# A change to a kernel

A Trainium2 kernel in raw Bass. Each change is traced through the code before it is run; then its result is given, and at the end why.

## The inputs

From the reference program:

~~~python
kernel_name = 'mk_xattn_seq_d4_seqx_r4_2c7aa2'
~~~

The reference program's inputs, by name, type and shape:

~~~text
x: float32 [4, 1024, 256]
ctx_2048: float32 [4, 154, 512]
mask_S_fk1: float32 [1024]
mask_S_fk0: float32 [1024]
L0_xattn_Wq: float32 [256, 1024]
L0_xattn_Wk: float32 [512, 1024]
L0_xattn_Wv: float32 [512, 1024]
L0_xattn_Wo: float32 [1024, 256]
L0_xattn_bo: float32 [256]
L0_xattn_token_indices_A: int32 [2]
L0_xattn_token_indices_B: int32 [2]
L1_xattn_wq: float32 [256, 256]
L1_xattn_wk: float32 [512, 64]
L1_xattn_wv: float32 [512, 64]
L1_xattn_wo: float32 [256, 256]
L1_xattn_norm_w: float32 [256]
L2_xattn_Wq: float32 [256, 1024]
L2_xattn_Wk: float32 [512, 1024]
L2_xattn_Wv: float32 [512, 1024]
L2_xattn_Wo: float32 [1024, 256]
L2_xattn_bo: float32 [256]
L2_xattn_token_indices_A: int32 [2]
L2_xattn_token_indices_B: int32 [2]
L3_xattn_wq: float32 [256, 256]
L3_xattn_wk: float32 [512, 64]
L3_xattn_wv: float32 [512, 64]
L3_xattn_wo: float32 [256, 256]
L3_xattn_norm_w: float32 [256]
~~~

## The kernel

This version passes the check below. Parts that the changes do not touch are left out, as marked.

~~~python
from contextlib import ExitStack
import concourse.bass as bass
from concourse import mybir
F32 = mybir.dt.float32
F32R = mybir.dt.float32r
BF16 = mybir.dt.bfloat16
I32 = mybir.dt.int32
ALU = mybir.AluOpType
ACT = mybir.ActivationFunctionType
AX_X = mybir.AxisListType.X
P = 128
B, S, C = 4, 1024, 256
KEYS, CT = 154, 512
REST = KEYS - P
H = 16
DW, DN = 64, 16
KVN = 4
TOK = 512
KC, KCT = C // P, CT // P
ALLK = B * KEYS
WI = H * DW
EPS = 1e-5
SUPPRESS = 20.0
ROW_M = 32
STEPS = 16
def split3(lhs_hi, lhs_lo, rhs_hi, rhs_lo):
    return ((lhs_hi, rhs_hi), (lhs_hi, rhs_lo), (lhs_lo, rhs_hi))
def scratch_tensors(nc):
    def d(name, shape, dt):
        return nc.dram_tensor("scratch_" + name, shape, dt).ap()
    return dict(
        stream=d("stream", (B, 2, P, KC, TOK), F32),
        maskrows=d("maskrows", (2, 6, TOK), BF16),
        keyrows=d("keyrows", (2, 6, KEYS), BF16),
        wq_hi=d("wq_hi", (2, P, KC, WI), F32), wq_lo=d("wq_lo", (2, P, KC, WI), F32),
        wo_hi=d("wo_hi", (2, P, H // 2, C), F32), wo_lo=d("wo_lo", (2, P, H // 2, C), F32),
        nq_hi=d("nq_hi", (2, P, KC, C), F32), nq_lo=d("nq_lo", (2, P, KC, C), F32),
        no_hi=d("no_hi", (2, P, KC, C), F32), no_lo=d("no_lo", (2, P, KC, C), F32),
# ... lines 39 to 45 stand in the diff
    )
def prepare(nc, ins, dr):
    ctx = ExitStack()
    with ctx:
        def sb(name, shape, dt=F32):
            return ctx.enter_context(nc.sbuf_tensor(name, shape, dt))
        def sem(name):
            return ctx.enter_context(nc.semaphore(name))
        ident = sb("p_ident", [P, P])
        tokens_in = sb("p_tokens_in", [P, 2, 4, C])
        tokens_t = sb("p_tokens_t", [P, 2, KC, TOK])
        ctx_in = sb("p_ctx_in", [P, 5, CT])
        ctx_hi = sb("p_ctx_hi", [P, KCT, ALLK], F32R)
        ctx_lo = sb("p_ctx_lo", [P, KCT, ALLK], F32R)
        SETS, OUTS = 4, 4
        raw = sb("p_raw", [P, SETS * 2048])
        hi = sb("p_hi", [P, SETS * 2048], F32R)
        lo = sb("p_lo", [P, SETS * 2048], F32R)
        normw = sb("p_normw", [P, KC])
        kout_hi = sb("p_kout_hi", [P, OUTS, ALLK], F32R)
        kout_hib = sb("p_kout_hib", [P, OUTS, ALLK], BF16)
        kout_lob = sb("p_kout_lob", [P, OUTS, ALLK], BF16)
        vout = sb("p_vout", [P, OUTS, 512])
# ... lines 69 to 78 left out
        ps = ctx.enter_context(nc.psum_tensor("p_ps", [P, 8, 512], F32))
# ... lines 80 to 95 left out
        s_st = [sem(f"p_product_stored{i}") for i in range(OUTS)]
# ... lines 97 to 103 left out
        def weight_pieces(p):
            wq, wk, wv, wo = ins[f"L{2 * p}_xattn_Wq"], ins[f"L{2 * p}_xattn_Wk"], ins[f"L{2 * p}_xattn_Wv"], ins[f"L{2 * p}_xattn_Wo"]
            nq, nk, nv, no = (ins[f"L{2 * p + 1}_xattn_{w}"] for w in ("wq", "wk", "wv", "wo"))
# ... lines 107 to 121 left out
        for i, (p, name, src, st) in enumerate(pieces):
            if name in ("wk0", "wk1"):
                jobs += [(i, "k", 4 * int(name[2]) + m) for m in range(4)]
            elif name == "nk":
                jobs += [(i, "nk", 0)]
# ... lines 127 to 130 left out
        last_job = {i: max(n for n, j in enumerate(jobs) if j[0] == i) for i in range(len(pieces)) if used(i)}
        def wait_piece_free(eng, i):
# ... lines 133 to 137 left out
            else:
                stored = sum(not used(k) for k in range(j))
                eng.wait_ge(s_wst[stored % 4], 32 * (stored // 4 + 1))
        def store_job(sp, n):
            i, kind, what = jobs[n]
            p, stored = pieces[i][0], s_st[n % OUTS]
# ... lines 144 to 154 stand in the diff
                cols = slice(half * 512, half * 512 + 512)
                to = dr["wv"][p, t, :, cols] if t < B else dr["wv_rest"][p, :, cols]
                sp.dma_start(to, vout[0:P if t < B else B * REST, n % OUTS, :]).then_inc(stored, 64)
            else:
                to = dr["nv"][p, what] if what < B else dr["nv_rest"][p]
                sp.dma_start(to, nvout[0:P if what < B else B * REST, n % OUTS]).then_inc(stored, 64)
        rows_ready = []
        @block.vector
        def _(dve):
            for k in range(KCT):
                dve.wait_ge(s_ct, k + 1)
                for half, (a, z) in enumerate(((0, 512), (512, ALLK))):
                    bank = (k % 2) * 2 + half
                    nc.vector.tensor_copy(ctx_hi[:, k, a:z], ps[:, bank, 0:z - a]).then_inc(s_cs, 1)
                dve.wait_ge(s_cs, 4 * k + 2)
                for half, (a, z) in enumerate(((0, 512), (512, ALLK))):
                    bank = (k % 2) * 2 + half
                    nc.vector.tensor_tensor(ctx_lo[:, k, a:z], ps[:, bank, 0:z - a], ctx_hi[:, k, a:z], ALU.subtract).then_inc(s_cs, 1)
# ... lines 173 to 191 left out
            def make_key_numbers():
# ... lines 193 to 195 left out
                link(nc.vector.tensor_scalar(idxf[:, 1, :], idxf[:, 0, :], 0.0, float(KEYS), ALU.is_lt, ALU.mult))
# ... lines 197 to 206 left out
            def take_product(n, i, kind, what):
                dve.wait_ge(s_mm, n + 1)
                if n >= OUTS:
                    dve.wait_ge(s_st[n % OUTS], 64 * (n // OUTS))
                bank = 2 * (n % 3)
                if kind in ("k", "nk"):
                    m = P if kind == "k" else KVN * DN
                    parts = [(ps[0:m, bank + half, 0:z - a], a, z) for half, (a, z) in enumerate(((0, 512), (512, ALLK)))]
                    for src, a, z in parts:
                        nc.vector.tensor_copy(kout_hi[0:m, n % OUTS, a:z], src)
                        last = nc.vector.tensor_copy(kout_hib[0:m, n % OUTS, a:z], src)
# ... lines 218 to 225 stand in the diff
                else:
                    dve.wait_ge(s_ones, 1)
                    m = P if what < B else B * REST
                    src = ps[0:m, bank, 0:KVN * DN].rearrange("p (v g d) -> p v g d", g=2, d=DN)
                    dst = nvout[0:m, n % OUTS].rearrange("p (v g) d -> p v g d", g=2)
                    for g in range(2):
                        last = nc.vector.tensor_copy(dst[:, :, g, g * DN:g * DN + DN], src[:, :, g, :])
                last.then_inc(s_ev, 1)
            for i in range(len(pieces)):
                if i < NX:
                    take_stream(i)
                for n, job in enumerate(jobs):
# ... lines 238 to 249 left out
        def _(sp):
            def load_piece(i):
                if i >= SETS:
                    sp.wait_ge(s_lo, i - SETS + 1)
                p, name, src, st = pieces[i]
                sp.dma_start(view(raw, i), src).then_inc(s_w[i % SETS], 16)
# ... lines 256 to 259 left out
            with nc.allow_non_contiguous_dma(reason="columns of norm weights"):
                sp.dma_start(ctx_in[:, 0:B, :], ins["ctx_2048"][:, 0:P].rearrange("b p d -> p b d")).then_inc(s_c, 16)
                for b in range(B):
                    sp.dma_start(ctx_in[b * REST:(b + 1) * REST, B, :], ins["ctx_2048"][b, P:KEYS]).then_inc(s_c, 16)
# ... lines 264 to 275 left out
                for p in range(2):
                    for a, name in enumerate("AB"):
                        at = 4 * p + 2 * a
                        sp.dma_start(idx[:, at:at + 2], ins[f"L{2 * p}_xattn_token_indices_{name}"].rearrange("(a n) -> a n", a=1)).then_inc(s_small, 16)
# ... lines 280 to 291 left out
                for t in range(2):
                    sp.dma_start(dr["maskrows"][t:t + 1].rearrange("o (a r) n -> o a r n", a=2),
                                 mpart[:, :, :, t * TOK:(t + 1) * TOK]).then_inc(s_rowst, 16)
# ... lines 295 to 298 left out
                for h in range(OUTS):
                    sp.wait_ge(s_st[h], 64 * len(range(h, len(jobs), OUTS)))
        @block.scalar
        def _(act):
            for i, (p, name, src, st) in enumerate(pieces):
                act.wait_ge(s_w[i % SETS], 16 * (i // SETS + 1))
                wait_piece_free(act, i)
                if name == "nq":
                    act.wait_ge(s_nw, 16 * (p + 1))
                    for k in range(KC):
                        nc.scalar.activation(view(raw, i)[:, k], view(raw, i)[:, k], ACT.Copy,
                                             scale=normw[:, k:k + 1]).then_inc(s_evh, 1)
                    act.wait_ge(s_evh, KC * (p + 1))
                nc.scalar.activation(view(hi, i), view(raw, i), ACT.Copy).then_inc(s_hi, 1)
                if st is not None:
                    act.wait_ge(s_lo, i + 1)
                    stored = s_wst[sum(not used(k) for k in range(i)) % 4]
                    act.dma_start(st[0], view(hi, i).bitcast(F32)).then_inc(stored, 16)
                    act.dma_start(st[1], view(lo, i).bitcast(F32)).then_inc(stored, 16)
# ... lines 318 to 320 left out
        def _(pool):
# ... lines 322 to 326 left out
            nc.gpsimd.iota(keyno[:], pattern=[[1, KEYS]], base=0, channel_multiplier=0).then_inc(s_ones, 1)
            for i, (p, name, src, st) in enumerate(pieces):
                pool.wait_ge(s_hi, i + 1)
                wait_piece_free(pool, i)
                nc.gpsimd.tensor_tensor(view(lo, i), view(raw, i), view(hi, i), ALU.subtract).then_inc(s_lo, 1)
        @block.tensor
        def _(pe):
# ... lines 334 to 351 left out
            def make_product(n, i, kind, what):
# ... lines 353 to 357 left out
                if kind in ("k", "nk"):
                    cols = slice((what % 4) * P, (what % 4) * P + P) if kind == "k" else slice(0, KVN * DN)
# ... lines 360 to 388 left out
def wide(n):
    return (n // 4) % 2 == 0
def block_of(n, j):
    return j ^ (n % 2)
def half_of(n):
    return HALF[n // 4]
def slot(n):
    return n % 2 if wide(n) else (n % 4) // 2
# ... lines 397 to 456 left out
        what, n, k = (entry.split() + ["0"])[:3]
# ... lines 458 to 463 left out
    return n if what in CHUNK_KEYS else n // 4
# ... lines 465 to 486 left out
class Signal:
    def __init__(self, sem, kinds, times=1, only=range(STEPS)):
        self.sem, self.times = sem, times
        self.number, self.value, made = {}, {}, 0
        for r in ROUNDS:
            for what, n, k, turn in WINDOW:
                if what in kinds and n in only and present(r + turn, what, n):
                    made += times
                    self.value[(r + turn, what, n, k)] = made
        for what, n, k, turn in WINDOW:
            if what in kinds:
                self.number[(what, n, k)] = len(self.number)
    def after(self, w, *key):
        return self.value.get((w, *key), 0)
def wait(eng, sem, value):
    if value > 0:
        eng.wait_ge(sem, value)
GENERAL = [(*x, m) for x in WINDOW if x[0] in ("query", "max", "turn", "output", "square", "rate")
           for m in range(KC if x[0] == "output" else 1)]
assert len(GENERAL) % GB == 0
BANK = {(*use[:3], use[4]): i % GB for i, use in enumerate(GENERAL)}
def run_layers(nc, ins, dr):
    ctx = ExitStack()
    with ctx:
        def sb(name, shape, dt=F32):
            return ctx.enter_context(nc.sbuf_tensor(name, shape, dt))
        def sem(name):
            return ctx.enter_context(nc.semaphore(name))
        def signal(name, *kinds, times=1):
            return Signal(sem(name), kinds, times)
        x = sb("x", [P, 2, KC, TOK])
        wq = [sb(f"wq_{a}", [P, KC, WI], F32R) for a in ("hi", "lo")]
        wo = [sb(f"wo_{a}", [P, H // 2, C], F32R) for a in ("hi", "lo")]
        nq = [sb(f"nq_{a}", [P, KC, C], F32R) for a in ("hi", "lo")]
# ... lines 521 to 536 stand in the diff
        wide_sums = sb("wide_sums", [P, TOK])
        spread_sums, inv = sb("spread_sums", [P, TOK // 8]), sb("inv", [P, TOK // 8])
        inv_b, inv_n = sb("inv_b", [P, 2, TOK]), sb("inv_n", [P, 2, TOK])
        a_hi, a_lo = sb("a_hi", [P, 2, TOK], F32R), sb("a_lo", [P, 2, TOK], F32R)
        tops = sb("tops", [P, 2, 4, 4], BF16)
        meansq, rate, power = sb("meansq", [P, 4]), sb("rate", [P, 4]), sb("power", [P, 4])
        ident, ident_bf, ones = sb("ident", [P, P]), sb("ident_bf", [P, P], BF16), sb("ones", [P, 1])
        sel, sel_rest = sb("sel", [P, 4, 32]), sb("sel_rest", [P, 4, 32])
        general = ctx.enter_context(nc.psum_tensor("general", [P, GB, 512], F32))
# ... lines 546 to 555 stand in the diff
        ident_ready = sem("ident_ready")
        masks_loaded = sem("masks_loaded")
        wide_query_loaded, key_rows_loaded, wide_out_loaded = sem("wide_query_loaded"), sem("key_rows_loaded"), sem("wide_out_loaded")
        bias_loaded = sem("bias_loaded")
# ... lines 560 to 565 left out
        inv_loaded = [Signal(sem("wide_inv_loaded"), ("scale",), 32, (0, 2)), Signal(sem("narrow_inv_loaded"), ("scale",), 16 * 8, (1, 3))]
        pe_query, pe_max, pe_turn = signal("pe_query", "query"), signal("pe_max", "max"), signal("pe_turn", "turn")
        pe_score, pe_value = signal("pe_score", "rest", "score"), signal("pe_value", "value")
        pe_output, pe_square, pe_rate = signal("pe_output", "output", times=KC), signal("pe_square", "square"), signal("pe_rate", "rate")
        act_split, act_query, act_exp = signal("act_split", "split", "rate"), signal("act_query", "query"), signal("act_exp", "rest", "score")
# ... lines 571 to 576 stand in the diff
        dve_square, dve_rate = signal("dve_square", "square"), signal("dve_rate", "rate")
        pool_split, pool_rate = signal("pool_split", "split", "rate"), signal("pool_rate", "square")
        pool_parts = Signal(sem("pool_parts"), ("scale",), only=(1, 3))
        pool_scale, dve_low = signal("pool_scale", "scale"), signal("dve_low", "low")
        reader = {"query": dve_query, "max": dve_max, "turn": act_turn, "output": dve_output,
# ... lines 582 to 590 left out
        def last_query(w, c):
            before_w, before = back_chunk(w, c)
            return (before_w, "query", 4 * before + 3, 1) if before % 2 == 0 else (before_w, "query", 4 * before + 2, 0)
# ... lines 594 to 596 left out
        def _(sp):
            def load_wide_query(p, at, to):
                for i, a in enumerate(("hi", "lo")):
                    sp.dma_start(wq[i][:, :, at:to].bitcast(F32), dr["wq_" + a][p, :, :, at:to]).then_inc(wide_query_loaded, 16)
            def load_key_rows(p):
                for par in range(2):
# ... lines 603 to 606 left out
                    sp.dma_start(every(w_aux), rows[:, None, 0:P].to_broadcast([6, 8, P])).then_inc(key_rows_loaded, 16)
                    sp.dma_start(every(w_top), rows[:, None, :].to_broadcast([6, 8, KEYS])).then_inc(key_rows_loaded, 16)
                for j in range(4):
                    a = 64 * (1 - j % 2)
                    rests = w_aux_rest[a:a + 6].rearrange("p (g j) k -> p g j k", j=4)
                    sp.dma_start(rests[:, :, j, 0:REST],
                                 dr["keyrows"][p][:, None, P:KEYS].to_broadcast([6, 4, REST])).then_inc(key_rows_loaded, 16)
# ... lines 614 to 616 left out
            def load_wide_out(p, at, to):
                for i, a in enumerate(("hi", "lo")):
                    sp.dma_start(wo[i][:, at:to].bitcast(F32), dr["wo_" + a][p, :, at:to]).then_inc(wide_out_loaded, 16)
# ... lines 620 to 622 left out
            def load_narrow_out(p):
                for i, a in enumerate(("hi", "lo")):
                    for j in range(4):
                        src = dr["no_" + a][p].rearrange("(v j i) k n -> v j i k n", j=4, i=DN)
                        for v in range(2):
                            at = 32 * block_of(v, j) + DN * v
                            sp.dma_start(no[i][at:at + DN].bitcast(F32), src[v, j]).then_inc(narrow_out_loaded, 16)
            def cols(src, b):
                return src[..., bass.ds(b * P, P)], src[..., bass.ds(b * REST + B * P, REST)]
            def load_wide_keys(p, b, part):
                def go(dst, src, loaded=wkeys_loaded):
                    sp.dma_start(dst, src).then_inc(loaded, 16)
                def every(buf, par):
                    return buf.rearrange("p (h two) k -> p h two k", two=2)[:, :, par, :]
                if part == 0:
                    for par in range(2):
                        rows = slice(64 * par, 64 * par + 64)
                        main, rest = cols(dr["wk_hib"][p, rows], b)
                        go(every(w_top[rows], par)[:, :, 0:P], main, wtops_loaded)
                        go(every(w_top[rows], par)[:, :, P:KEYS], rest, wtops_loaded)
                elif part < 3:
                    par = part - 1
                    rows = slice(64 * par, 64 * par + 64)
                    main, _ = cols(dr["wk_hi"][p, rows], b)
                    rest = dr["wk_rest"][p, rows][..., bass.ds(b * REST, REST)]
                    for half in range(2):
                        to = slice(64 * half, 64 * half + 64)
                        go(every(w_pair[to], par).bitcast(F32), main)
                        go(every(w_rest[to], par)[:, :, 0:REST], rest)
                    main, _ = cols(dr["wk_lob"][p, rows], b)
                    go(every(w_aux[rows], par), main)
                else:
                    go(w_val[:], dr["wv"][p, bass.ds(b, 1)].rearrange("o p n -> p (o n)"))
                    for j in range(4):
                        dst = w_val_rest[32 * j:32 * j + REST].rearrange("p (g d) -> p g d", d=DW)
                        src = dr["wv_rest"][p, bass.ds(b * REST, REST)].rearrange("p (g j d) -> p g j d", j=4, d=DW)
                        go(dst, src[:, :, j, :])
            def load_narrow_keys(p, b, j):
                def go(dst, src):
                    sp.dma_start(dst, src).then_inc(nkeys_loaded, 16)
                def by_unit(src, w):
# ... lines 664 to 680 stand in the diff
                if j == 0:
                    go(n_val[:], dr["nv"][p, bass.ds(b, 1)].rearrange("o p g d -> p (o g) d"))
            def load_x(t, b):
                sp.dma_start(x[:, t], dr["stream"][bass.ds(b, 1), t].rearrange("o p k n -> p (o k) n")).then_inc(x_loaded[t], 16)
            def load_early(t, b):
                sp.dma_start(xn[:], dr["stream"][bass.ds(b, 1), t].rearrange("o p k n -> p (o k) n")).then_inc(early_loaded.sem, 16)
            def load_masks():
                for t in range(2):
                    for par in range(2):
                        a = 64 * (1 - par)
                        sp.dma_start(q_aux[a:a + 6, t].rearrange("p s (j two) n -> p (s j) two n", two=2)[:, :, par, :],
                                     dr["maskrows"][t][:, None, :].to_broadcast([6, 4, TOK])).then_inc(masks_loaded, 16)
# ... lines 693 to 697 left out
            def by_part(rows):
                return rows.rearrange("r (a n) -> (r a) n", n=TOK // 8)
            def spread_inverses(c, batch):
                rows = dr["inverses"][c % 2]
                for h in range(2):
                    if c % 2 == 0:
                        dst = inv_b[64 * h:64 * h + 64, :, :]
                        src = rows.rearrange("(h i g) n -> g h i n", h=2, i=2)[batch:batch + 1, 1 - h]
                        sp.dma_start(dst, src.to_broadcast([64, 2, TOK])).then_inc(inv_loaded[0].sem, 16)
                    else:
                        for j in range(4):
                            at = 32 * j + DN * h
                            src = rows[4 * j + 2 * batch + h:4 * j + 2 * batch + h + 1]
                            sp.dma_start(inv_n[at:at + DN, h, :], src.to_broadcast([DN, TOK])).then_inc(inv_loaded[1].sem, 16)
            def one_round(r):
                for what, c, k, turn in WINDOW:
# ... lines 714 to 717 left out
                    if what == "sums":
# ... lines 719 to 721 left out
                        else:
                            wait(sp, act_keep.sem, act_keep.after(w, "value", 4 * c + 3, 1))
                            at = place(chunk_tile(c, 0))
                            for v in range(2):
                                sp.dma_start(dr["sums"].rearrange("(j g v) n -> j g v n", g=2, v=2)[:, :, v, :],
                                             kept[DN * (1 - v):P:32, at + v:at + 4:2, :]).then_inc(sums_stored.sem, 16)
# ... lines 728 to 731 left out
                    elif what == "inverse":
                        wait(sp, dve_invert.sem, dve_invert.after(w, what, c, 0))
                        before_w, before = (w, c - 2) if c > 1 else (w - 1, c + 2)
                        wait(sp, pool_scale.sem, pool_scale.after(before_w, "scale", before, OUT_BATCHES[before] - 1))
# ... lines 736 to 738 left out
                    elif what == "scale" and k + 1 < OUT_BATCHES[c]:
                        wait(sp, pool_scale.sem, pool_scale.after(w, what, c, k))
# ... lines 741 to 761 left out
                    elif what == "early" and (w, c) != (0, 0):
# ... lines 763 to 765 left out
                        wait(sp, pool_split.sem, pool_split.after(before_w, *key))
# ... lines 767 to 781 left out
            sp.wait_ge(rows_cleared, ROWS_CLEARED)
# ... lines 783 to 785 left out
            sp.wait_ge(cleared, CLEARED)
# ... lines 787 to 794 left out
            for part in range(KVN):
                load_narrow_keys(0, 0, part)
# ... lines 797 to 799 left out
        def _(act):
            def do(it, what, n, k):
                if what == "split":
                    wait(act, early_loaded.sem, early_loaded.after(it, what, n, k))
                    wait(act, pe_query.sem, pe_query.after(*last_query(it, n)))
                    nc.scalar.activation(x_hi[:], xn[:], ACT.Copy).then_inc(act_split.sem, 1)
                elif what == "squares":
# ... lines 807 to 809 left out
                    wait(act, pool_split.sem, pool_split.after(before_w, "split", before, 0))
                    nc.scalar.activation(xn[:], x[:, HALF[n]], ACT.Square).then_inc(act_square.sem, 1)
                elif what == "rate":
                    wait(act, dve_rate.sem, dve_rate.after(it, what, n, k))
                    wait(act, pe_query.sem, pe_query.after(*last_query(it, n)))
                    nc.scalar.activation(x_hi[:], xn[:], ACT.Copy).then_inc(act_split.sem, 1)
                elif what == "query":
# ... lines 817 to 824 stand in the diff
                    before_w, before = back_step(it, n, 3 if what == "rest" else 1)
                    wait(act, pe_value.sem, pe_value.after(before_w, "value", before, 1))
                    if what == "rest":
                        dst = probs_rest[:, n % 4, :]
                    else:
                        dst = probs[:, k, :]
                    scale = (DW if wide(n) else DN) ** -0.5
                    nc.scalar.activation(dst, score_ps[:, number % 2, :], ACT.Exp, scale=scale).then_inc(act_exp.sem, 1)
                elif what == "turn":
                    if (it, n) == (0, 0):
# ... lines 835 to 844 stand in the diff
                        return
                    wait(act, pe_value.sem, pe_value.after(it, what, n, k))
                    for tile in (first_tile(n), first_tile(n) + 1) if wide(n) else (first_tile(n) - 1, first_tile(n)):
                        old, ago = (n // 4 - 2) % 4, int(n < 8)
                        i = (tile - chunk_tile(n // 4, 0)) // 2
                        wait(act, dve_low.sem, dve_low.after(it - ago, "low", old, i))
                        wait(act, act_norm.sem, act_norm.after(it - ago, "norm", old, i))
                        nc.scalar.activation(kept[:, place(tile), :], out_ps[:, tile % 2, :], ACT.Copy).then_inc(act_keep.sem, 1)
                elif what == "sums":
                    if n % 2 == 0:
                        wait(act, pe_value.sem, pe_value.after(it, "value", 4 * n + 3, 1))
                        wait(act, sums_stored.sem, sums_stored.after(it - (n == 0), what, 2 - n, 0))
                        nc.scalar.activation(wide_sums[:], sum_ps[:], ACT.Copy).then_inc(act_sums.sem, 1)
                elif what == "norm":
                    wait(act, pool_scale.sem, pool_scale.after(it, "scale", n, k))
                    before_w, before = (it, n) if k else back_chunk(it, n)
                    wait(act, pe_output.sem, pe_output.after(before_w, "output", before, (k or OUT_BATCHES[before]) - 1))
                    for i in range(1 + (n + 1) % 2):
                        tile = chunk_tile(n, 2 * k + i)
                        last = nc.scalar.activation(a_hi[:, i, :], kept[:, place(tile), :], ACT.Copy)
# ... lines 865 to 867 left out
        def _(pool):
            for buf in (w_pair, n_pair, w_rest, n_pair_rest, inv_n):
                nc.gpsimd.memset(buf[:].bitcast(F32), 0.0).then_inc(cleared, 1)
# ... lines 871 to 873 left out
                                    pattern=[[-1, P]], channel_multiplier=1).then_inc(ident_ready, 1)
            nc.gpsimd.memset(power[:], -0.5).then_inc(ident_ready, 1)
            pool.wait_ge(ident_ready, 3)
            nc.gpsimd.tensor_copy(ident_bf[:], ident[:]).then_inc(ident_ready, 1)
# ... lines 878 to 883 stand in the diff
                    if done[0]:
                        pool.wait_ge(rows_filled, done[0])
                    done[0] += 1
                    nc.gpsimd.affine_select(out=rows, in_=rows, compare_op=ALU.not_equal, fill=1.0, base=-first,
                                            pattern=pattern, channel_multiplier=1).then_inc(rows_filled, 1)
                for par in range(2):
                    a = 64 * (1 - par) + ROW_M
                    for j in (par, par + 2):
                        heads = w_aux[a:a + 4].rearrange("p (g j) k -> p g j k", j=4)
# ... lines 893 to 902 stand in the diff
                    wait(pool, act_split.sem, act_split.after(it, what, n, k))
# ... lines 904 to 909 stand in the diff
                elif what == "scale":
                    wait(pool, inv_loaded[n % 2].sem, inv_loaded[n % 2].after(it, what, n, k))
                    wait(pool, act_keep.sem, act_keep.after(it, *tile_key(chunk_tile(n, 2 * k + 1))))
                    tiles = [kept[:, place(chunk_tile(n, 2 * k + i)), :] for i in range(2)]
                    for i in range(2):
                        last = nc.gpsimd.tensor_tensor(tiles[i], tiles[i], (inv_b, inv_n)[n % 2][:, i, :], ALU.mult)
                    if n % 2:
                        last.then_inc(pool_parts.sem, 1)
                        wait(pool, pool_parts.sem, pool_parts.after(it, "scale", n, k))
                        last = nc.gpsimd.tensor_tensor(tiles[0], tiles[0], tiles[1], ALU.add)
                    last.then_inc(pool_scale.sem, 1)
# ... lines 921 to 929 stand in the diff
            nc.vector.memset(ones[:], 1.0)
            for g in range(4):
                nc.vector.memset(sel[:, g, 8 * g:8 * g + 8], 1.0)
                for j in range(4):
                    last = nc.vector.memset(sel_rest[32 * j:32 * j + REST, g, 8 * g:8 * g + 8], 1.0)
            last.then_inc(filled, 1)
            def do(it, what, n, k):
                if what == "query":
# ... lines 938 to 943 stand in the diff
                    last = nc.vector.tensor_tensor(q_pair[0:64, s, j + 1, :], ps[64:P], q_pair[64:P, s, j + 1, :], ALU.subtract)
                    last.then_inc(dve_query.sem, 1)
                elif what == "max":
# ... lines 947 to 950 left out
                    sub, pair = k % 4, k // 4
                    src = bank_of((what, n, k, 0))[:, 0:2 * KEYS].rearrange("p (h k) -> p h k", h=2)
                    last = nc.vector.tensor_reduce(tops[:, n % 2, sub, 2 * pair:2 * pair + 2], src, AX_X, ALU.max)
# ... lines 954 to 959 left out
                elif what == "low":
                    wait(dve, act_norm.sem, act_norm.after(it, "norm", n, k))
                    for i in range(1 + (n + 1) % 2):
                        tile = chunk_tile(n, 2 * k + i)
                        last = nc.vector.tensor_tensor(a_lo[:, i, :], kept[:, place(tile), :], a_hi[:, i, :], ALU.subtract)
# ... lines 965 to 996 left out
        def _(pe):
            pe.wait_ge(ident_ready, 4)
            pe.wait_ge(wide_query_loaded, WIDE_QUERY)
            def bank(it, use):
                at = [(*g[:3], g[4]) for g in GENERAL].index(use)
                turn, back = GENERAL[at][3], at - GB
                while True:
                    what, n, k, of, m = GENERAL[back % len(GENERAL)]
# ... lines 1005 to 1013 left out
            def do(it, what, n, k):
                if what == "query":
# ... lines 1016 to 1019 left out
                    if n == 3 * 4:
                        wait(pe, nkeys_loaded, (it + 1) * NKEYS)
                    if n % 4 == 0 and k == 0:
                        key = ("split" if wide(n) else "rate", n // 4, 0)
                        wait(pe, pool_split.sem, pool_split.after(it, *key))
                    ps = bank(it, (what, n, k, 0))
                    w, at = (wq, 2 * (n % 4) + k) if wide(n) else (nq, (n % 4) // 2)
                    at = slice(at * P, at * P + P)
                    pairs = [q for c in range(KC) for q in split3(w[0][:, c, at], w[1][:, c, at], x_hi[:, c, :], x_lo[:, c, :])]
                    for i, (l, r) in enumerate(pairs):
                        last = nc.tensor.matmul(ps, l, r, start=(i == 0), stop=(i == len(pairs) - 1))
                    last.then_inc(pe_query.sem, 1)
                elif what == "max":
                    if k == 0 or k == 4 and wide(n):
                        wait(pe, dve_aux.sem, dve_aux.after(it, *query_for(n, k // 4)))
                        if n == 0:
                            wait(pe, wtops_loaded, (it + 1) * WTOPS)
# ... lines 1037 to 1040 left out
                    sub, pair = slice(k % 4 * P, k % 4 * P + P), k // 4
                    q = q_aux[:, half_of(n), slot(n)]
                    if wide(n):
                        for i in range(2):
                            last = nc.tensor.matmul(ps[:, i * KEYS:(i + 1) * KEYS], q[:, 2 * pair + i, sub],
# ... lines 1046 to 1052 stand in the diff
                    wait(pe, dve_max.sem, dve_max.after(it, "max", n, 7))
                    ps = bank(it, (what, n, k, 0))
                    for sub in range(4):
                        last = nc.tensor.transpose(ps[0:4].bitcast(BF16)[:, sub * P:(sub + 1) * P], tops[:, n % 2, sub, :], ident_bf[:])
                    last.then_inc(pe_turn.sem, 1)
                elif what in ("rest", "score"):
# ... lines 1059 to 1061 left out
                    if (what, n) == ("rest", 0):
                        wait(pe, wkeys_loaded, (it + 1) * WKEYS)
                    if (what, n, it) == ("rest", 0, 0):
                        wait(pe, rows_filled, 16)
                        wait(pe, filled, 1)
# ... lines 1067 to 1072 stand in the diff
                            nc.tensor.matmul(ps[32 * j:32 * j + 32], w_rest[:, 4 * g + j], q_pair[:, s, j, :].bitcast(F32),
                                             start=True, stop=False, skip_group_check=True)
# ... lines 1075 to 1088 stand in the diff
                    tile, g = first_tile(n) + (k if wide(n) else 0), n % 4
                    old_w, old = back_tile(it, tile, 2)
                    wait(pe, act_keep.sem, act_keep.after(old_w, *tile_key(old)))
                    if n in (0, 8) and k == 0:
                        wait(pe, act_sums.sem, act_sums.after(it - (n == 0), "sums", 2 - n // 4, 0))
                    rest = probs_rest[:, n % 4, :]
                    if wide(n):
# ... lines 1096 to 1099 left out
                        if k == 1:
                            for j in range(4):
                                nc.tensor.matmul(sum_ps[SUMS[j]], sel[:, g, :], probs[:, j, :],
                                                 start=(g == 0), stop=False, skip_group_check=True)
                            for side in range(2):
                                for j in range(4):
                                    rows, at = slice(32 * j, 32 * j + REST), 64 * (j % 2) + 32 * side
                                    cols = slice(g * DW + 32 * side, g * DW + 32 * side + 32)
                                    nc.tensor.matmul(out_ps[at:at + 32, j // 2, :], w_val_rest[rows, cols], rest[rows],
# ... lines 1109 to 1113 left out
                    else:
                        out = out_ps[:, tile % 2, :]
                        for j in range(4):
                            at = 32 * block_of(n, j)
                            last = nc.tensor.matmul(out[at:at + 32], n_val[:, g, :], probs[:, j, :],
                                                    start=True, stop=False, skip_group_check=True)
                        if n % 2:
                            for step in (n - 1, n):
                                for j in range(4):
                                    rows, at = slice(32 * j, 32 * j + REST), 32 * block_of(step, j)
# ... lines 1124 to 1126 left out
                elif what == "output":
# ... lines 1128 to 1133 left out
                    wait(pe, dve_low.sem, dve_low.after(it, "low", n, k))
# ... lines 1135 to 1151 left out
                elif what == "rate":
                    wait(pe, pool_rate.sem, pool_rate.after(it, "square", n, k))
# ... lines 1154 to 1157 left out
            def query_for(n, k):
                return ("query", n, k) if wide(n) else ("query", n - n % 2, 0)
            each_batch(pe, do)
def store_outputs(nc, dr, out):
    ctx = ExitStack()
    with ctx:
        def sem(name):
            return ctx.enter_context(nc.semaphore(name))
# ... lines 1166 to 1168 left out
        ps = ctx.enter_context(nc.psum_tensor("o_ps", [P, 8, 512], F32))
# ... lines 1170 to 1172 left out
        stored = sem("o_stored")
        block = ctx.enter_context(nc.Block())
        @block.sync
        def _(sp):
            for i in range(2 * B):
                sp.dma_start(xt[:, i], dr["stream"][i // 2, i % 2]).then_inc(loaded[i], 16)
            for i in range(2 * B):
                for e in range(2):
                    sp.wait_ge(taken[e], i + 1)
                sp.dma_start(out.rearrange("b (c t p) d -> (b c) p t d", t=4, p=P)[i], tokens[:, i]).then_inc(stored, 16)
            sp.wait_ge(stored, 16 * 2 * B)
# ... lines 1184 to 1217 left out
    dr = scratch_tensors(nc)
# ... lines 1219 to 1221 left out
def kernel(**inputs):
# ... lines 1223 to 1228 left out
    for name in _INS:
        a = _np.ascontiguousarray(inputs[name])
        arrays[f"in_{name}_dram"] = a
        ins[name] = nc.dram_tensor(f"in_{name}_dram", a.shape, _mybir.dt.from_np(a.dtype), kind="ExternalInput").ap()
# ... lines 1233 to 1236 left out
~~~

## The check

Each version is built for the chip and then run in the instruction-level simulator with its race detector on. The run must end, and the outputs must be finite and agree with the reference within bounds. A version can fail by a data race, a semaphore race, a deadlock, NaN or inf, wrong values, a read of memory that it has not written, or a refusal by the build. The simulator fills memory that was never written with NaN and refuses most reads of bytes that still belong to an earlier tile.

## Change 1, to the kernel above

~~~diff
--- before.py
+++ after.py
@@ -39,7 +39,7 @@
         wk_hi=d("wk_hi", (2, P, H // 2, ALLK), F32), wk_rest=d("wk_rest", (2, P, H // 2, B * REST), F32),
         wk_lob=d("wk_lob", (2, P, H // 2, ALLK), BF16), wk_hib=d("wk_hib", (2, P, H // 2, ALLK), BF16),
         nk_hi=d("nk_hi", (2, KVN * DN, ALLK), F32),
-        nk_lob=d("nk_lob", (2, KVN * DN, ALLK), BF16), nk_hib=d("nk_hib", (2, KVN * DN, ALLK), BF16),
+        nk_lo=d("nk_lo", (2, KVN * DN, ALLK), F32), nk_hib=d("nk_hib", (2, KVN * DN, ALLK), BF16),
         wv=d("wv", (2, B, P, WI), F32), wv_rest=d("wv_rest", (2, B * REST, WI), F32),
         nv=d("nv", (2, B, P, KVN, 32), F32), nv_rest=d("nv_rest", (2, B * REST, KVN, 32), F32),
         sums=d("sums", (H, TOK), F32), inverses=d("inverses", (2, H, TOK), F32),
@@ -144,11 +144,14 @@
             sp.wait_ge(s_ev, n + 1)
             if kind in ("k", "nk"):
                 m = P if kind == "k" else KVN * DN
-                for name, buf in (("hi", kout_hi), ("hib", kout_hib), ("lob", kout_lob)):
+                for name, buf in (("hi", kout_hi), ("hib", kout_hib)):
                     to = dr["wk_" + name][p, :, what, :] if kind == "k" else dr["nk_" + name][p]
                     of = buf[0:m, n % OUTS, :]
-                    sp.dma_start(to, of.bitcast(F32) if name == "hi" else of).then_inc(stored, 32 if (kind, name) == ("nk", "lob") else 16)
-                if kind == "k":
+                    sp.dma_start(to, of.bitcast(F32) if name == "hi" else of).then_inc(stored, 16)
+                if kind == "nk":
+                    sp.dma_start(dr["nk_lo"][p], kout_hi[m:2 * m, n % OUTS, :].bitcast(F32)).then_inc(stored, 32)
+                else:
+                    sp.dma_start(dr["wk_lob"][p, :, what, :], kout_lob[:, n % OUTS, :]).then_inc(stored, 16)
                     sp.dma_start(dr["wk_rest"][p, :, what, :], vout[:, n % OUTS, 0:B * REST]).then_inc(stored, 16)
             elif kind == "v":
                 half, t = what
@@ -218,8 +221,9 @@
                     link(last)
                     if kind == "k":
                         nc.vector.tensor_copy(vout[:, n % OUTS, 0:B * REST], ps[:, bank + 1, 0:B * REST])
+                    low = kout_lob[0:m, n % OUTS, :] if kind == "k" else kout_hi[m:2 * m, n % OUTS, :]
                     for src, a, z in parts:
-                        last = nc.vector.tensor_tensor(kout_lob[0:m, n % OUTS, a:z], src, kout_hi[0:m, n % OUTS, a:z], ALU.subtract)
+                        last = nc.vector.tensor_tensor(low[:, a:z], src, kout_hi[0:m, n % OUTS, a:z], ALU.subtract)
                 elif kind == "v":
                     m = P if what[1] < B else B * REST
                     last = nc.vector.tensor_copy(vout[0:m, n % OUTS, :], ps[0:m, bank, :])
@@ -521,16 +525,17 @@
         no = [sb(f"no_{a}", [P, KVN // 2, C], F32R) for a in ("hi", "lo")]
         bias = sb("bias", [P, KC])
         w_pair, n_pair = (sb(a + "_pair", [P, H, P], F32R) for a in "wn")
-        w_aux, n_aux = (sb(a + "_aux", [P, H, P], BF16) for a in "wn")
+        w_aux = sb("w_aux", [P, H, P], BF16)
         w_top, n_top = (sb(a + "_top", [P, H, KEYS], BF16) for a in "wn")
         w_rest, w_aux_rest = sb("w_rest", [P, H, 32]), sb("w_aux_rest", [P, H, 32], BF16)
-        n_pair_rest, n_aux_rest = sb("n_pair_rest", [P, KVN, P], F32R), sb("n_aux_rest", [P, KVN, P], BF16)
+        n_pair_rest = sb("n_pair_rest", [P, KVN, 2, P], F32R)
         w_val, w_val_rest = sb("w_val", [P, WI]), sb("w_val_rest", [P, 4 * DW])
         n_val, n_val_rest = sb("n_val", [P, KVN, 32]), sb("n_val_rest", [P, KVN, 32])
         x_hi, x_lo = sb("x_hi", [P, KC, TOK], F32R), sb("x_lo", [P, KC, TOK], F32R)
         xn = sb("xn", [P, KC, TOK])
         q_pair = sb("q_pair", [P, 2, 4, TOK], F32R)
         q_aux = sb("q_aux", [P, 2, 2, 4, TOK], BF16)
+        n_query = sb("n_query", [P, 2, TOK], BF16)
         probs = sb("probs", [P, 4, TOK])
         probs_rest = sb("probs_rest", [P, 4, TOK])
         kept = sb("kept", [P, KEPT, TOK])
@@ -546,10 +551,10 @@
         score_ps = ctx.enter_context(nc.psum_tensor("score_ps", [P, 2, 512], F32))
         out_ps = ctx.enter_context(nc.psum_tensor("out_ps", [P, 2, 512], F32))
         sum_ps = ctx.enter_context(nc.psum_tensor("sum_ps", [P, 512], F32))
-        ROWS_CLEARED, CLEARED = 6, 9
+        ROWS_CLEARED, CLEARED = 4, 10
         WIDE_QUERY, KEY_ROWS, WIDE_OUT = 16 * 2, 16 * 8, 16 * 2
         NARROW_QUERY, NARROW_OUT = 16 * 2, 16 * 16
-        WTOPS, WKEYS, NKEYS = 16 * 4, 16 * 15, 16 * 53
+        WTOPS, WKEYS, NKEYS = 16 * 4, 16 * 15, 16 * 49
         cleared = sem("cleared")
         rows_cleared = sem("rows_cleared")
         filled, rows_filled = sem("filled"), sem("rows_filled")
@@ -571,6 +576,7 @@
         act_turn, act_keep, act_norm = signal("act_turn", "turn"), signal("act_keep", "value"), signal("act_norm", "norm")
         act_square = signal("act_square", "squares")
         dve_aux, dve_query = signal("dve_aux", "query"), signal("dve_query", "query")
+        pool_query = Signal(sem("pool_query"), ("query",), 1, [n for n in range(STEPS) if not wide(n)])
         act_sums = Signal(sem("act_sums"), ("sums",), only=(0, 2))
         dve_max, dve_invert = signal("dve_max", "max"), signal("dve_invert", "inverse")
         dve_output = signal("dve_output", "output", times=KC)
@@ -664,17 +670,16 @@
                     return src.rearrange("(u i) k -> i u k", i=DN)
                 heads = lambda buf: buf.rearrange("p (u j) k -> p u j k", j=4)[:, :, j, :]
                 main, rest = cols(dr["nk_hi"][p], b)
-                for half in range(2):
-                    to = slice(64 * half + DN * j, 64 * half + DN * j + DN)
-                    go(heads(n_pair[to]).bitcast(F32), by_unit(main, P))
-                    go(n_pair_rest[to, :, 32 * j:32 * j + REST].bitcast(F32), by_unit(rest, REST))
-                lo, lo_rest = cols(dr["nk_lob"][p], b)
+                lo, lo_rest = cols(dr["nk_lo"][p], b)
+                for part, (of, of_rest) in enumerate(((main, rest), (main, rest), (lo, lo_rest))):
+                    at = 32 * part + DN * (j % 2)
+                    to = slice(at, at + DN)
+                    go(heads(n_pair[to]).bitcast(F32), by_unit(of, P))
+                    go(n_pair_rest[to, :, j // 2, 32 * j:32 * j + REST].bitcast(F32), by_unit(of_rest, REST))
                 hi, hi_rest = cols(dr["nk_hib"][p], b)
                 for par in range(2):
                     to = slice(64 * par + DN * j, 64 * par + DN * j + DN)
                     odd = lambda ap: ap.rearrange("p (v two) k -> p v two k", two=2)[:, :, par, :]
-                    go(odd(heads(n_aux[to])), odd(by_unit(lo, P)))
-                    go(odd(n_aux_rest[to, :, 32 * j:32 * j + REST]), odd(by_unit(lo_rest, REST)))
                     go(odd(heads(n_top[to]))[:, :, 0:P], odd(by_unit(hi, P)))
                     go(odd(heads(n_top[to]))[:, :, P:KEYS], odd(by_unit(hi_rest, REST)))
                 go(n_val_rest[32 * j:32 * j + REST], dr["nv_rest"][p, bass.ds(b * REST, REST)])
@@ -817,8 +822,13 @@
                     wait(act, pe_query.sem, pe_query.after(it, what, n, k))
                     ps = bank_of((what, n, k, 0))
                     s, j = slot(n), 2 * k
-                    nc.scalar.activation(q_pair[0:64, s, j, :], ps[0:64], ACT.Copy)
-                    nc.scalar.activation(q_pair[64:P, s, j + 1, :], ps[64:P], ACT.Copy).then_inc(act_query.sem, 1)
+                    if wide(n):
+                        nc.scalar.activation(q_pair[0:64, s, j, :], ps[0:64], ACT.Copy)
+                        last = nc.scalar.activation(q_pair[64:P, s, j + 1, :], ps[64:P], ACT.Copy)
+                    else:
+                        for pair in range(4):
+                            last = nc.scalar.activation(q_pair[0:32, s, pair, :], ps[32 * pair:32 * pair + 32], ACT.Copy)
+                    last.then_inc(act_query.sem, 1)
                 elif what in ("rest", "score"):
                     wait(act, pe_score.sem, pe_score.after(it, what, n, k))
                     number = pe_score.number[(what, n, k)]
@@ -835,10 +845,14 @@
                         wait(act, cleared, CLEARED)
                     wait(act, pe_turn.sem, pe_turn.after(it, what, n, k))
                     ps = bank_of((what, n, k, 0))
-                    units = range(4) if wide(n) else (n % 2,)
-                    for j in units:
-                        a = 64 * (1 - j % 2) + ROW_M
-                        last = nc.scalar.activation(q_aux[a:a + 4, half_of(n), slot(n), j, :], ps[0:4].bitcast(BF16)[:, 0:TOK], ACT.Copy, scale=-1.0)
+                    tops_t = ps[0:4].bitcast(BF16)[:, 0:TOK]
+                    if wide(n):
+                        for j in range(4):
+                            a = 64 * (1 - j % 2) + ROW_M
+                            last = nc.scalar.activation(q_aux[a:a + 4, half_of(n), slot(n), j, :], tops_t, ACT.Copy, scale=-1.0)
+                    else:
+                        for pair in range(2):
+                            last = nc.scalar.activation(q_pair[96:100, slot(n), 2 * (n % 2) + pair, :], tops_t, ACT.Copy, scale=-1.0)
                     last.then_inc(act_turn.sem, 1)
                 elif what == "value":
                     if k == 0 if wide(n) else n % 2 == 0:
@@ -878,6 +892,7 @@
             pool.wait_ge(ident_ready, 4)
             def fill_rows():
                 pool.wait_ge(rows_cleared, ROWS_CLEARED)
+                pool.wait_ge(cleared, CLEARED)
                 wait(pool, pool_split.sem, pool_split.after(0, "split", 0, 0))
                 done = [0]
                 def diagonal(rows, pattern, first=0):
@@ -893,10 +908,10 @@
                         diagonal(heads[:, :, j, :], [[0, 4], [0, P]], first=j)
                         rests = w_aux_rest[a:a + 4].rearrange("p (g j) k -> p g j k", j=4)
                         diagonal(rests[:, :, j, 0:REST], [[0, 4], [0, REST]], first=j)
-                    for u in (par, par + 2):
-                        diagonal(n_aux[a:a + 4, 4 * u:4 * u + 4, :], [[-1, 4], [0, P]])
-                        rests = n_aux_rest[a:a + 4, u].rearrange("p (j k) -> p j k", j=4)
-                        diagonal(rests[:, :, 0:REST], [[-1, 4], [0, REST]])
+                for u in range(KVN):
+                    diagonal(n_pair[96:100, 4 * u:4 * u + 4, :], [[-1, 4], [0, P]])
+                for j in range(4):
+                    diagonal(n_pair_rest[96:100, :, j // 2, 32 * j:32 * j + REST], [[0, KVN], [0, REST]], first=j)
                 pool.wait_ge(rows_filled, done[0])
             def do(it, what, n, k):
                 if what in ("split", "rate"):
@@ -904,6 +919,10 @@
                     nc.gpsimd.tensor_tensor(x_lo[:], xn[:], x_hi[:], ALU.subtract).then_inc(pool_split.sem, 1)
                     if (what, n, it) == ("split", 0, 0):
                         fill_rows()
+                elif what == "query" and not wide(n):
+                    wait(pool, act_query.sem, act_query.after(it, what, n, k))
+                    q = q_pair[:, slot(n)]
+                    nc.gpsimd.tensor_copy(q[64:96], q[0:32]).then_inc(pool_query.sem, 1)
                 elif what == "square":
                     wait(pool, dve_square.sem, dve_square.after(it, what, n, k))
                     nc.gpsimd.tensor_tensor(rate[:], meansq[:], power[:], ALU.pow).then_inc(pool_rate.sem, 1)
@@ -921,9 +940,9 @@
             each_batch(pool, do)
         @block.vector
         def _(dve):
-            for buf in (w_top, q_aux, w_aux, w_aux_rest, n_aux, n_aux_rest):
+            for buf in (w_top, q_aux, w_aux, w_aux_rest):
                 nc.vector.memset(buf[:].bitcast(F32), 0.0).then_inc(rows_cleared, 1)
-            for buf in (n_top, n_val_rest, sel, sel_rest):
+            for buf in (n_top, q_pair, n_val_rest, sel, sel_rest):
                 nc.vector.memset(buf[:].bitcast(F32), 0.0).then_inc(cleared, 1)
             dve.wait_ge(rows_cleared, ROWS_CLEARED)
             dve.wait_ge(cleared, CLEARED)
@@ -938,6 +957,12 @@
                     wait(dve, act_query.sem, act_query.after(it, what, n, k))
                     ps = bank_of((what, n, k, 0))
                     t, s, j = half_of(n), slot(n), 2 * k
+                    if not wide(n):
+                        nc.vector.tensor_copy(n_query[:, s, :], ps).then_inc(dve_aux.sem, 1)
+                        for pair in range(4):
+                            last = nc.vector.tensor_tensor(q_pair[32:64, s, pair, :], ps[32 * pair:32 * pair + 32], q_pair[0:32, s, pair, :], ALU.subtract)
+                        last.then_inc(dve_query.sem, 1)
+                        return
                     nc.vector.tensor_copy(q_aux[0:64, t, s, j, :], q_pair[0:64, s, j, :])
                     nc.vector.tensor_copy(q_aux[64:P, t, s, j + 1, :], q_pair[64:P, s, j + 1, :]).then_inc(dve_aux.sem, 1)
                     nc.vector.tensor_tensor(q_pair[64:P, s, j, :], ps[0:64], q_pair[0:64, s, j, :], ALU.subtract)
@@ -1046,7 +1071,7 @@
                                                     w_top[:, 4 * (n % 4) + 2 * pair + i, :], start=True, stop=True)
                     else:
                         h = 4 * (n % 4) + 2 * pair
-                        last = nc.tensor.matmul(ps[:, 0:2 * KEYS], q[:, n % 2, sub],
+                        last = nc.tensor.matmul(ps[:, 0:2 * KEYS], n_query[:, slot(n), sub],
                                                 n_top[:, h:h + 2, :].rearrange("p h k -> p (h k)"), start=True, stop=True)
                     last.then_inc(pe_max.sem, 1)
                 elif what == "turn":
@@ -1067,6 +1092,8 @@
                     if what == "rest":
                         wait(pe, dve_query.sem, dve_query.after(it, *query_for(n, 1)))
                         wait(pe, act_turn.sem, act_turn.after(it, "turn", n, 0))
+                        if not wide(n):
+                            wait(pe, pool_query.sem, pool_query.after(it, *query_for(n, 1)))
                     s, t, g = slot(n), half_of(n), n % 4
                     if what == "rest" and wide(n):
                         for j in range(4):
@@ -1075,14 +1102,15 @@
                         for j in range(4):
                             last = nc.tensor.matmul(ps[32 * j:32 * j + 32], w_aux_rest[:, 4 * g + j], q_aux[:, t, s, j, :],
                                                     start=False, stop=True, skip_group_check=True)
+                    elif what == "rest":
+                        for pair in range(2):
+                            last = nc.tensor.matmul(ps, n_pair_rest[:, g, pair], q_pair[:, s, 2 * (n % 2) + pair, :],
+                                                    start=(pair == 0), stop=(pair == 1))
+                    elif wide(n):
+                        nc.tensor.matmul(ps, w_pair[:, 4 * g + k], q_pair[:, s, k, :], start=True, stop=False)
+                        last = nc.tensor.matmul(ps, w_aux[:, 4 * g + k], q_aux[:, t, s, k, :], start=False, stop=True)
                     else:
-                        h, unit = 4 * g + k, k if wide(n) else n % 2
-                        if what == "rest":
-                            keys = (n_pair_rest[:, g], n_aux_rest[:, g])
-                        else:
-                            keys = (w_pair[:, h], w_aux[:, h]) if wide(n) else (n_pair[:, h], n_aux[:, h])
-                        nc.tensor.matmul(ps, keys[0], q_pair[:, s, unit, :], start=True, stop=False)
-                        last = nc.tensor.matmul(ps, keys[1], q_aux[:, t, s, unit, :], start=False, stop=True)
+                        last = nc.tensor.matmul(ps, n_pair[:, 4 * g + k], q_pair[:, s, 2 * (n % 2) + k // 2, :], start=True, stop=True)
                     last.then_inc(pe_score.sem, 1)
                 elif what == "value":
                     wait(pe, act_exp.sem, act_exp.after(it, "score", n, 2 * k + 1))
~~~

### Trace

1. The hunks, in order.
- The DRAM scratch `nk_lob` (BF16) becomes `nk_lo` (F32).
- `store_job`: an nk job stores `hi`, `hib` and then `kout_hi[m:2 * m]`, with increments 16, 16 and 32.
- `take_product`: for nk the low part goes to `kout_hi[64:128]`.
- SBUF: `n_aux` and `n_aux_rest` go, `n_pair_rest` doubles to `[P, KVN, 2, P]`, and `n_query` is new.
- Constants: `ROWS_CLEARED` 4, `CLEARED` 10, `NKEYS = 16 * 49`.
- A new signal `pool_query` covers narrow query steps.
- `load_narrow_keys`: three parts of 32 rows, and no aux loads.
- ACT query and turn: narrow steps write `q_pair[0:32]` and `q_pair[96:100]`.
- Pool: `fill_rows` waits on `cleared`, draws new diagonals, and gains a query copy to rows 64:96.
- DVE: `q_pair` joins the memsets, and there is a new narrow query branch.
- PE: max reads `n_query`; narrow rest and score use `n_pair_rest` and `n_pair` alone.

2. Store counts. The slot wait is `dve.wait_ge(s_st[n % OUTS], 64 * (n // OUTS))`. A k job makes 16 for hi, 16 for hib, 16 for lob and 16 for rest, which is 64. An nk job makes 16 + 16 + 32 = 64. These agree.

3. Low part of nk. With m = 64, `low = kout_hi[64:128, n % OUTS, :]`. The two parts cover columns 0:512 and 512:616, which is all of ALLK. The subtraction reads PSUM rows 0:64 and `kout_hi[0:64]`, and `link(last)` precedes it. There is one PSUM input and one SBUF input, and the starts 0 and 64 are whole quadrants. The store follows `sp.wait_ge(s_ev, n + 1)`. Every byte of `nk_lo` is therefore written before it is loaded.

4. Space. The bytes removed are 16·128·2 = 4096 and 4·128·2 = 1024. The bytes added are 2048 for `n_pair_rest` and 2·512·2 = 2048 for `n_query`. The net change is 1024 bytes less per partition.

5. Clear counts. DVE increments `rows_cleared` for `w_top, q_aux, w_aux, w_aux_rest`, which is 4. `cleared` gets 5 from Pool (`w_pair, n_pair, w_rest, n_pair_rest, inv_n`) and 5 from DVE (`n_top, q_pair, n_val_rest, sel, sel_rest`), which is 10. Both match. Pool's new `pool.wait_ge(cleared, CLEARED)` comes after its own memsets, and DVE's memsets wait on nothing printed, so this wait ends.

6. Does the arithmetic of the narrow score hold? `ps[32*pair : 32*pair+32]` carries two heads of 16 rows. Rows 0:32 of `q_pair` take hi, 32:64 lo, and 64:96 Pool's copy of hi. For head 4u+j the keys sit at `32 * part + DN * (j % 2)`, with hi, hi, lo for parts 0, 1, 2. That gives hi·hi, hi·lo and lo·hi. Score k reads pair `2 * (n % 2) + k // 2`; for n = 5, k = 3 this is pair 3, heads 2 and 3 of the second unit. The other head's 16 rows in `n_pair` are zero from the memset, and rows 100:128 are zero there as well. The values come out right.

7. Diagonals and rest. `diagonal(n_pair[96:100, 4u:4u+4, :], [[-1, 4], [0, P]])` puts 1 where the row equals the head. The rest form uses `first=j` on columns 32j:32j+26 of half j // 2. DMA fills rows 0:96 and Pool fills rows 96:100, so they are disjoint. The rest matmul starts on pair 0 and stops on pair 1 over the same 128 columns, a legal accumulation group.

8. Ordering of the query copy. Pool waits `act_query` before reading `q[0:32]`. Rest on PE waits `dve_query`, `act_turn` and `pool_query` through `query_for(n, 1)`, which names the even step, and `pool_query` has a value for it at k = 0. The four scores follow rest on PE if the window puts them so; the window lines are left out.

9. Number of narrow key loads. Every `go` in `load_narrow_keys` increments `nkeys_loaded` by 16. First the old count, to test the method: two halves × 2 = 4, two parities × 4 = 8, and `n_val_rest` 1, giving 13 per j. Four j make 52, plus `n_val` at j == 0, makes 53. The old constant was `16 * 53`, so no hidden load takes part.

10. The new count. The loop over `((main, rest), (main, rest), (lo, lo_rest))` issues 3 × 2 = 6. The parity loop keeps only the two `n_top` loads, so 2 × 2 = 4. `n_val_rest` adds 1. That is 11 per j. Four j make 44, and `n_val` makes 45. The semaphore gains 45·16 = 720 per full load, while `NKEYS` is 49·16 = 784.

11. Where does this bite? PE runs `if n == 3 * 4: wait(pe, nkeys_loaded, (it + 1) * NKEYS)`. At it = 0 it needs 784. The startup loop `for part in range(KVN): load_narrow_keys(0, 0, part)` yields 720 and no more. A further 64 could come only from the reload for a later round. That reload overwrites `n_pair`, which chunk 3 of this round has yet to read on PE behind this very wait. The guards of the reload are in lines left out, but a reload held for those reads never starts. PE then stops at 720 of 784, ACT, DVE and Pool wait for PE, and SP waits for them. Were the reload not held, later rounds would fall behind by 64 each, and the last round has no reload after it to supply the shortfall.

12. Memset of `q_pair`. DVE now clears it late in its startup, and ACT's first query writes `q_pair[0:64, s, j]` after only `pe_query`. Is that ordered? PE's first query waits `ident_ready`, `wide_query_loaded` and `pool_split`; none of these printed waits involves DVE. ACT's `wait(act, cleared, CLEARED)` comes only at turn. Order would exist only if SP issues the first early load or the wide query load after `sp.wait_ge(cleared, CLEARED)`. Those startup loads are left out. A write-write race is a serious possibility here, but the printed lines do not settle it.

13. `n_query` reuse. Slot 0 is written at n = 4 and n = 12. DVE writes after `act_query`, which follows `pe_query` for the same step. The Trainium skill states that matmuls complete in program order, so earlier max reads placed ahead of that query on PE are done.

14. Weighing. The shortfall of 64 on `nkeys_loaded` is certain from printed lines: 45 loads against a constant for 49. The `q_pair` memset race would be met earlier in the run, but depends on unseen startup order. The certain fault ranks first, so PE is expected to hang at its wait for the narrow keys.

Verdict before the run: it deadlocks (chance of passing: 3 in 100).

### Result

The version failed with a data race.

~~~text
RaceCondition: Single-core race (core 0)
WRITE(q_pair) without proper synchronization with prior op WRITE(q_pair) which is DVE instruction #241, but this WRITE is only synchronized with DVE instructions through #235.
Prior Instruction I-8219 : DVE Memset out=[dt.float32@q_pair_set:[[4096, 128], [1, 4096]]] mode=Const constant=0  update:S[cleared]++1
Current Instruction I-3360 : ACT Activation wait:S[pe_query]>=1 out=[dt.float32r@q_pair_set:[[4096, 64], [1, 512]]] in=[dt.float32@general_set+1024:[[1536, 64], [1, 512]], 0, 1, 0] func=ActivationFunctionType.Copy 
~~~

## Trying a fix

Step 12 found it: DVE #241 is the `q_pair` memset behind `cleared`, while the ACT write waits only for `pe_query` at 1, covering DVE through #235. Wide queries fill both slots before narrow reads, so the memset can go and `CLEARED` becomes 9. Steps 9 to 11 supply the other mend: 45 loads.

~~~diff
--- before.py
+++ after.py
@@ -552,8 +552,8 @@
         out_ps = ctx.enter_context(nc.psum_tensor("out_ps", [P, 2, 512], F32))
         sum_ps = ctx.enter_context(nc.psum_tensor("sum_ps", [P, 512], F32))
-        ROWS_CLEARED, CLEARED = 4, 10
+        ROWS_CLEARED, CLEARED = 4, 9
         WIDE_QUERY, KEY_ROWS, WIDE_OUT = 16 * 2, 16 * 8, 16 * 2
         NARROW_QUERY, NARROW_OUT = 16 * 2, 16 * 16
-        WTOPS, WKEYS, NKEYS = 16 * 4, 16 * 15, 16 * 49
+        WTOPS, WKEYS, NKEYS = 16 * 4, 16 * 15, 16 * 45
         cleared = sem("cleared")
         rows_cleared = sem("rows_cleared")
@@ -943,5 +943,5 @@
             for buf in (w_top, q_aux, w_aux, w_aux_rest):
                 nc.vector.memset(buf[:].bitcast(F32), 0.0).then_inc(rows_cleared, 1)
-            for buf in (n_top, q_pair, n_val_rest, sel, sel_rest):
+            for buf in (n_top, n_val_rest, sel, sel_rest):
                 nc.vector.memset(buf[:].bitcast(F32), 0.0).then_inc(cleared, 1)
             dve.wait_ge(rows_cleared, ROWS_CLEARED)
~~~

With no memset, the reported pair of writes is gone. Rows 100:128 of `q_pair` keep finite values from wide queries, and they meet zero key rows. `cleared` now gets 5 from Pool and 4 from DVE, and 45 loads meet `16 * 45`. The main risk is a left-out window order that runs a narrow step before the wide ones, or an unguarded Pool write to rows 64:96. Both look unlikely, so a pass is expected. Chance of passing: 77 in 100.

The patched version failed with a data race.

~~~text
RaceCondition: Serialization hazard (Pool instruction with Q7 core 0 writing SBUF partitions 64-79 then Pool instruction with Q7 core 4 writing SBUF partitions 64-79): the earlier instruction is Pool instruction #68 and engine Pool is only synchronized with Pool instructions through #66 when the current instruction issues; two Q7 cores both reading, or both writing, the same 16 SBUF partitions at the same time can corrupt data and hang the Pool engine (seen on trn2 hardware). Make the Pool engine wait for the earlier instruction's completion before it issues the current one.
Earlier instruction:
I-7631 :  PL TensorCopy wait:S[act_query]>=18 out=[dt.float32r@q_pair_set+264192:[[4096, 32], [1, 2048]]] in=[dt.float32r@q_pair_set+2048:[[4096, 32], [1, 2048]]]  update:S[pool_query]++1
Current instruction:
[cut]
~~~

### A second try, on top of the first

The first patch removed the reported `q_pair` memset race; a second fault that it had hidden shows. Pool #68 copies `q_pair` rows 0:32 to 64:96 after `act_query` reaches 18. Cores are counted from the operand's start partition, so core 0 writes partitions 64-79, which core 4 writes in an instruction starting at partition 0. The current instruction is cut, but Pool is synchronized only through #66 when it issues. The `tensor_copy` in the new query branch introduced this: its `pool_query` is awaited by PE, never by Pool. Full-width split, rate, square and scale work can also stand before a copy, with the core maps reversed. Completion must therefore be awaited on both sides. Waiting after each of these branches covers every order without relying on the left-out window.

~~~diff
--- before.py
+++ after.py
@@ -918,4 +918,5 @@
                     wait(pool, act_split.sem, act_split.after(it, what, n, k))
                     nc.gpsimd.tensor_tensor(x_lo[:], xn[:], x_hi[:], ALU.subtract).then_inc(pool_split.sem, 1)
+                    wait(pool, pool_split.sem, pool_split.after(it, what, n, k))
                     if (what, n, it) == ("split", 0, 0):
                         fill_rows()
@@ -924,7 +925,9 @@
                     q = q_pair[:, slot(n)]
                     nc.gpsimd.tensor_copy(q[64:96], q[0:32]).then_inc(pool_query.sem, 1)
+                    wait(pool, pool_query.sem, pool_query.after(it, what, n, k))
                 elif what == "square":
                     wait(pool, dve_square.sem, dve_square.after(it, what, n, k))
                     nc.gpsimd.tensor_tensor(rate[:], meansq[:], power[:], ALU.pow).then_inc(pool_rate.sem, 1)
+                    wait(pool, pool_rate.sem, pool_rate.after(it, what, n, k))
                 elif what == "scale":
                     wait(pool, inv_loaded[n % 2].sem, inv_loaded[n % 2].after(it, what, n, k))
@@ -938,4 +941,5 @@
                         last = nc.gpsimd.tensor_tensor(tiles[0], tiles[0], tiles[1], ALU.add)
                     last.then_inc(pool_scale.sem, 1)
+                    wait(pool, pool_scale.sem, pool_scale.after(it, what, n, k))
             each_batch(pool, do)
         @block.vector
~~~

Each wait asks for the count that its own preceding Pool increment produces, so none can deadlock. Every copy then starts after earlier full-width Pool work has finished, and later work starts after the copy. No counts or space change. The remaining risk is a different hidden fault in the narrow layout or the key reload, since the run stopped soon after the first narrow queries. A pass remains more likely than not. Chance of passing: 80 in 100.

The patched version passed the check.

The pass confirms the three edits of the first try and the four Pool waits together; no hunk ran alone, and the patched version was not run on a chip. The waits cure the core conflict but add more order than it needs: full-width instructions with one core map now also wait for each other, giving up that overlap. "Wide queries fill both slots before narrow reads" rested on the left-out window order.

## Why change 1 failed

The deciding rule for the first fault is the one on the Trainium skill's architecture page: engines run in parallel and only semaphores order them. Before the change no memset touched `q_pair`, so the wide copy's wait was enough. A chip could be harmed too: a memset landing late would zero query values (not run).

The second fault has its own rule. The Trainium skill's GPSIMD page states that consecutive Pool instructions are no barrier between Q7 cores. The message adds that two cores both reading or both writing the same 16 partitions can corrupt data and hang Pool on trn2. Before the change Pool had no query copy whose output starts at partition 64, so the printed split, square and scale work kept one map of cores to partitions.

The trace in hindsight. Step 12 reached the exact pair but closed with "the printed lines do not settle it", and step 14 put the hang first. The startup order was not printed, yet two printed waits hinted at a race. ACT takes `wait(act, cleared, CLEARED)` only at `(0, 0)` of `turn`, after the query. `fill_rows`, which runs after Pool's first split, still takes `pool.wait_ge(cleared, CLEARED)`. The first would be needless had the first query already followed `cleared`, and the second had the first early load followed it. Step 14 said itself that the race would be met earlier in the run, yet ranked the hang first.

Step 6 checked rows 100:128 for zeros only on the key side. It never asked what `q_pair` holds there, which would have raised the question whether the memset was needed.

Step 8 followed the query copy from ACT through Pool to PE. It did not compare the copy's core map with that of the Pool instructions around it, and so missed the second fault.

The recount of steps 9 to 11 stands: 11 × 4 + 1 = 45 loads, 720 against 784. The patched version sets `16 * 45`. The hang itself was never run, because the race stopped the first run and the constant was mended with it.

To carry over. When a change adds a startup memset of a buffer that another engine writes early, follow the first such write's semaphore chain back to the memset's signal. A wait on that signal placed after the write orders nothing for it. When it adds a Pool instruction with another start partition, compare its core map with those of its Pool neighbours. Where the maps give the same 16 partitions to different cores, look for a completion wait between the two instructions, whichever of them comes first.
